# First full version of a graph-attention layer: layernorm and projection preamble, then a five-engine pipeline over adjacency tiles with two load slots and a four-deep score ring

A Trainium2 kernel in raw Bass, reviewed for correctness before it was run.

## The reference

~~~python
import numpy as np
import jax
import jax.numpy as jnp
def _softmax(x, axis=-1):
    return jax.nn.softmax(x, axis=axis)
def _gelu(x):
    return jax.nn.gelu(x, approximate=True)
def _silu(x):
    return jax.nn.silu(x)
def _sigmoid(x):
    return jax.nn.sigmoid(x)
def _layernorm(x, axis=-1, eps=1e-5):
    m = jnp.mean(x, axis=axis, keepdims=True)
    v = jnp.var(x, axis=axis, keepdims=True)
    return (x - m) / jnp.sqrt(v + eps)
def _scatter_add(tgt, idx, src, axis=0):
    return tgt.at[idx].add(src)
def _segment_sum(src, seg, n):
    return jax.ops.segment_sum(src, seg, n)
kernel_name = 'mk_adj_preln_d1_adj_256_d006ec'
def setup_inputs(seed: int = 0):
    np.random.seed(seed)
    _w = jnp.asarray
    def _rec_inputs():
        import jax
        import jax.numpy as jnp
        _gk = jax.random.key(seed)
        x = -0.000929 + 1 * jax.random.normal(jax.random.fold_in(_gk, 1), (8192, 256), jnp.float32)
        _a = jax.random.bernoulli(jax.random.fold_in(_gk, 2), 0.00390625, (8192, 8192))
        _a = jnp.logical_or(_a, jnp.swapaxes(_a, -1, -2))
        _a = jnp.logical_or(_a, jnp.eye(8192, dtype=bool))
        _af = _a.astype(jnp.float32)
        _af = _af * jax.random.uniform(jax.random.fold_in(_gk, 3), (8192, 8192), jnp.float32, 0.05, 1)
        adj = _af
        return x, adj
    x, adj = _rec_inputs()
    def _L0_gnn_setup():
        import jax, jax.numpy as jnp
        import numpy as np
        N = 4096
        IN = 256
        H = 8
        D = 32
        ALPHA = 0.2
        key = jax.random.key(seed)
        ks = jax.random.split(key, 9)
        xav = lambda k, sh: jax.random.normal(k, sh, jnp.float32) * np.float32(np.sqrt(2.0 / (sh[0] + sh[-1])))
        return {'x': jax.random.normal(ks[0], (N, IN), jnp.float32), 'adj_matrix': jax.random.uniform(ks[1], (N, N), jnp.float32), 'W': xav(ks[2], (H * D, IN)), 'We': xav(ks[3], (H, 1)), 'be': jnp.zeros((H,), jnp.float32), 'a_src': xav(ks[4], (H, D)), 'a_dst': xav(ks[5], (H, D)), 'Wr': xav(ks[6], (H * D, IN)), 'br': jnp.zeros((H * D,), jnp.float32)}
    _L0_gnn_all = _L0_gnn_setup()
    _L0_gnn_in = {k: v for k, v in _L0_gnn_all.items() if k in ('W', 'We', 'be', 'a_src', 'a_dst', 'Wr', 'br', )}
    del _L0_gnn_all
    return {
        "x": x,
        "adj": adj,
        "L0_gnn_W": _L0_gnn_in["W"],
        "L0_gnn_We": _L0_gnn_in["We"],
        "L0_gnn_be": _L0_gnn_in["be"],
        "L0_gnn_a_src": _L0_gnn_in["a_src"],
        "L0_gnn_a_dst": _L0_gnn_in["a_dst"],
        "L0_gnn_Wr": _L0_gnn_in["Wr"],
        "L0_gnn_br": _L0_gnn_in["br"],
    }
def reference(x, adj, L0_gnn_W, L0_gnn_We, L0_gnn_be, L0_gnn_a_src, L0_gnn_a_dst, L0_gnn_Wr, L0_gnn_br):
    import jax
    import jax.numpy as jnp
    def _L0_gnn_ref(x, adj_matrix, W, We, be, a_src, a_dst, Wr, br):
        import jax, jax.numpy as jnp
        import numpy as np
        N = 4096
        IN = 256
        H = 8
        D = 32
        ALPHA = 0.2
        n = x.shape[0]
        h = (x @ W.T).reshape(n, H, D)
        s_src = jnp.einsum('nhd,hd->nh', h, a_src)
        s_dst = jnp.einsum('nhd,hd->nh', h, a_dst)
        attn = s_src[:, None, :] + s_dst[None, :, :]
        attn = attn + adj_matrix[:, :, None] * We[:, 0] + be
        mask = (adj_matrix > 0)[:, :, None]
        attn = jnp.where(mask, attn, -jnp.inf)
        attn = jax.nn.leaky_relu(attn, ALPHA)
        attn = jax.nn.softmax(attn, axis=1)
        h_out = jnp.einsum('ijh,jhd->ihd', attn, h).reshape(n, H * D)
        return h_out + x @ Wr.T + br
    h = jnp.maximum(_layernorm(x, axis=-1), 0.0)
    x = x + _L0_gnn_ref(h, adj, L0_gnn_W, L0_gnn_We, L0_gnn_be, L0_gnn_a_src, L0_gnn_a_dst, L0_gnn_Wr, L0_gnn_br)
    return x
_drawn_inputs = setup_inputs
def setup_inputs(seed=0):
    import zlib
    import numpy as np
    out = dict(_drawn_inputs(seed))
    spreads = {'L0_gnn_be': (0.0, 0.8), 'L0_gnn_br': (0.0, 0.1)}
    factors = {'L0_gnn_We': 4.996, 'L0_gnn_a_src': 3.188}
    for name, (base, spread) in spreads.items():
        noise = np.random.default_rng([zlib.crc32(name.encode()), seed]).standard_normal(out[name].shape)
        drawn = base * np.exp(spread * noise) if base else spread * noise
        out[name] = jnp.asarray(drawn.astype(out[name].dtype))
    for name, factor in factors.items():
        out[name] = (out[name] * factor).astype(out[name].dtype)
    return out
~~~

## The kernel

A first version; none has passed the check yet.

The kernel normalises x, projects it through W, Wr and the two attention vectors, and stores per-node tables in DRAM. It then walks the 8192x8192 adjacency in steps of 1024 rows by 256 columns. Each step masks and transposes the tile, forms leaky-ReLU scores per head as a linear part plus a ReLU part, exponentiates, and accumulates weighted sums and denominators in five PSUM banks. Loads are double-buffered, the mask and transpose of the next step run during the current one, the adds are split between VectorE and GpSimd, and ScalarE runs each exp two heads behind its relu.

~~~python
import concourse.bass as bass
from concourse import mybir
from contextlib import ExitStack
F32 = mybir.dt.float32
BF16 = mybir.dt.bfloat16
I32 = mybir.dt.int32
ALU = mybir.AluOpType
ACT = mybir.ActivationFunctionType
AX = mybir.AxisListType
RMAX = bass.bass_isa.ReduceOp.max
P = 128
N, C = 8192, 256
H, D = 8, 32
CK = C // P
SLOPE = 0.2
EPS = 1e-5
T = N // P
IB = 1024
NIB = N // IB
NI = IB // P
JT = 2
JC = JT * P
NQ = N // JC
SLOTS = 2
RING = 4
U = H
POOL_ADD = (1, 2, 4, 5, 7)
NPA = len(POOL_ADD)
LAG = 2
HW = D + 1
HX = H * HW + H
BIG = 2.0 ** 100
TINY = 2.0 ** -70
LO, HI = 1e-30, 1e25
PER_BANK = 512 // HW
BLOCKS = NI * H
OBANKS = -(-BLOCKS // PER_BANK)
def gat_layer(nc, x, adj, W, We, be, a_src, a_dst, Wr, br, out):
    ctx = ExitStack()
    with ctx:
        def sb(name, shape, dt=F32):
            return ctx.enter_context(nc.sbuf_tensor(name, shape, dt))
        def sem(name):
            return ctx.enter_context(nc.semaphore(name))
        table_dram = nc.dram_tensor("table_dram", [N, HX], F32).ap()
        resid_dram = nc.dram_tensor("resid_dram", [N, C], F32).ap()
        ssrc_dram = nc.dram_tensor("ssrc_dram", [H, N], F32).ap()
        raw = sb("raw", [P, SLOTS, NI, JC])
        pen = sb("pen", [P, NI, JC], BF16)
        adjT = sb("adjT", [P, 2, 2, JT, IB])
        zs = sb("zs", [P, RING, JT, IB])
        ps = sb("ps", [P, RING, JT, IB])
        srow = sb("srow", [P, 2, H, IB])
        table = sb("table", [P, SLOTS, JT, HX])
        resid = sb("resid", [P, NI, C])
        result = sb("result", [P, NI, C])
        rsum = sb("rsum", [P, BLOCKS])
        inlo = sb("inlo", [P, BLOCKS])
        inrange = sb("inrange", [P, BLOCKS])
        fine = sb("fine", [P, BLOCKS])
        eye = sb("eye", [P, P])
        zeros = sb("zeros", [P, 512], BF16)
        w_all = sb("w_all", [P, H])
        w_mag = sb("w_mag", [P, H])
        w_abs = sb("w_abs", [P, H])
        w_sgn = sb("w_sgn", [P, H])
        w_neg = sb("w_neg", [P, H], I32)
        be_all = sb("be_all", [P, H])
        br_all = sb("br_all", [P, C])
        smax = sb("smax", [P, 2 * H])
        smax_all = sb("smax_all", [P, 2 * H])
        most = sb("most", [P, H])
        most_be = sb("most_be", [P, H])
        most_relu = sb("most_relu", [P, H])
        shift = sb("shift", [P, H])
        xs = srow[:, :, :, :].rearrange("p a h i -> p (a h i)").rearrange("p (t c) -> p t c", c=C)
        pool = ps[:, :, :, :].rearrange("p s j i -> p (s j i)")
        used = [0]
        def part(n):
            used[0] += n
            assert used[0] <= RING * JT * IB
            return pool[:, used[0] - n:used[0]]
        wsb = part(2 * CK * C).rearrange("p (m o k) -> p m o k", m=2, o=CK)
        amat = part(CK * 2 * H).rearrange("p (o m) -> p o m", o=CK)
        acol = part(CK * 2).rearrange("p (o m) -> p o m", o=CK)
        wall = part(CK * (2 * C + 2 * H)).rearrange("p (k n) -> p k n", k=CK)
        stats = part(T * 6).rearrange("p (t s) -> p t s", s=6)
        mv = part(T * 2).rearrange("p (t s) -> p t s", s=2)
        rstd = part(T)
        nmr = part(T)
        xn = part(2 * C).rearrange("p (s c) -> p s c", s=2)
        xb = part(2 * C).rearrange("p (s c) -> p s c", s=2)
        hnT = part(2 * CK * P).rearrange("p (s k i) -> p s k i", s=2, k=CK)
        tt = part(2 * H).rearrange("p (s h) -> p s h", s=2)
        et = part(2 * H).rearrange("p (s h) -> p s h", s=2)
        tab = part(2 * HX).rearrange("p (s n) -> p s n", s=2)
        rs = part(2 * C).rearrange("p (s c) -> p s c", s=2)
        ssT = part(2 * P).rearrange("p (s c) -> p s c", s=2)
        banks = [ctx.enter_context(nc.psum_tensor(f"bank{i}", [P, 512], F32)) for i in range(8)]
        OB, TB = banks[:OBANKS], banks[OBANKS:OBANKS + 2]
        flip, projA, projB = banks[0:2], banks[2:4], banks[4:6]
        consts_ready = sem("consts_ready")
        eye_zero = sem("eye_zero")
        amat_zero = sem("amat_zero")
        w_here = sem("w_here")
        small_here = sem("small_here")
        x_here = sem("x_here")
        amat_ready = sem("amat_ready")
        wsgn_step = sem("wsgn_step")
        wT_done = sem("wT_done")
        wT_kept = sem("wT_kept")
        stat_done = sem("stat_done")
        aggr_done = sem("aggr_done")
        rstd_done = sem("rstd_done")
        norm_ready = sem("norm_ready")
        xn_ready = sem("xn_ready")
        xb_ready = sem("xb_ready")
        xn_free = sem("xn_free")
        flip_done = sem("flip_done")
        hnT_ready = sem("hnT_ready")
        proj_done = sem("proj_done")
        proj_read = sem("proj_read")
        t_ready = sem("t_ready")
        et_ready = sem("et_ready")
        tab_ready = sem("tab_ready")
        stored = sem("stored")
        smax_step = sem("smax_step")
        smax_ready = sem("smax_ready")
        smax_spread = sem("smax_spread")
        shift_step = sem("shift_step")
        shift_ready = sem("shift_ready")
        step_here = [sem(f"step_here{s}") for s in range(SLOTS)]
        step_free = sem("step_free")
        pen_ready = sem("pen_ready")
        masked = sem("masked")
        tb_filled = sem("tb_filled")
        tb_free = sem("tb_free")
        folded = sem("folded")
        srow_here = [sem(f"srow_here{b}") for b in range(2)]
        resid_here = sem("resid_here")
        z_ready = sem("z_ready")
        relu_ready = sem("relu_ready")
        sum_dve = sem("sum_dve")
        sum_pool = sem("sum_pool")
        p_ready = sem("p_ready")
        p_free = sem("p_free")
        acc_free = sem("acc_free")
        rsum_ready = sem("rsum_ready")
        scaled = sem("scaled")
        result_ready = sem("result_ready")
        range_step = sem("range_step")
        out_done = sem("out_done")
        def block_ap(b):
            return OB[b // PER_BANK][:, (b % PER_BANK) * HW:(b % PER_BANK + 1) * HW]
        def bank_blocks(k):
            return PER_BANK * k, min(BLOCKS, PER_BANK * (k + 1))
        def blocks_of_rows():
            return
        block = ctx.enter_context(nc.Block())
        @block.sync
        def _(sp):
            sp.dma_start(wsb[:, 0], W.rearrange("(o p) k -> p o k", p=P)).then_inc(w_here, 16)
            sp.dma_start(wsb[:, 1], Wr.rearrange("(o p) k -> p o k", p=P)).then_inc(w_here, 16)
            sp.dma_start(acol[:, :, 0], a_dst.rearrange("(o g) d -> (g d) o", o=CK),
                         allow_slow_non_contiguous=True).then_inc(small_here, 16)
            sp.dma_start(acol[:, :, 1], a_src.rearrange("(o g) d -> (g d) o", o=CK),
                         allow_slow_non_contiguous=True).then_inc(small_here, 16)
            sp.dma_start(w_all[:, :], We.rearrange("h a -> a h").partition_broadcast(P)).then_inc(small_here, 16)
            sp.dma_start(be_all[:, :], be.partition_broadcast(P)).then_inc(small_here, 16)
            sp.dma_start(br_all[:, :], br.partition_broadcast(P)).then_inc(small_here, 16)
            for g in range(8):
                n = T // 8
                sp.dma_start(xs[:, g * n:(g + 1) * n, :],
                             x[g * n * P:(g + 1) * n * P, :].rearrange("(t p) c -> p t c", p=P)).then_inc(x_here, 16)
            with sp.Fori(0, T // 2) as it:
                for k in range(2):
                    t = it * 2 + k
                    sp.wait_ge(tab_ready, t + 1)
                    sp.dma_start(table_dram[bass.ds(t * P, P), :], tab[:, k, :]).then_inc(stored, 16)
                    sp.dma_start(resid_dram[bass.ds(t * P, P), :], rs[:, k, :]).then_inc(stored, 16)
                    sp.dma_start(ssrc_dram[:, bass.ds(t * P, P)], ssT[0:H, k, :]).then_inc(stored, 16)
            sp.wait_ge(stored, 16 * 3 * T)
            def load(ib, jq, q, s):
                sp.wait_ge(step_free, q + 1)
                sp.dma_start(raw[:, s], adj[bass.ds(ib * IB, IB), bass.ds(jq * JC, JC)]
                             .rearrange("(n p) j -> p n j", p=P)).then_inc(step_here[s], 16)
                sp.dma_start(table[:, s], table_dram[bass.ds(jq * JC, JC), :]
                             .rearrange("(n p) c -> p n c", p=P)).then_inc(step_here[s], 16)
            with sp.Fori(0, NIB) as ib:
                with sp.Fori(0, NQ // SLOTS) as it:
                    for s in range(SLOTS):
                        load(ib, it * SLOTS + s, ib * NQ + it * SLOTS + s, s)
            load(0, 0, NIB * NQ, 0)
            sp.wait_ge(out_done, 16 * NIB)
        @block.gpsimd
        def _(gp):
            gp.memset(eye[:, :], 0.0).then_inc(eye_zero, 1)
            gp.memset(zeros[:, :], 0.0).then_inc(consts_ready, 1)
            gp.memset(amat[:, :, :], 0.0).then_inc(amat_zero, 1)
            gp.wait_ge(eye_zero, 1)
            gp.affine_select(out=eye[:, :], in_=eye[:, :], compare_op=ALU.not_equal, fill=1.0, base=0,
                             pattern=[[-1, P]], channel_multiplier=1).then_inc(consts_ready, 1)
            gp.wait_ge(x_here, 16 * 8)
            gp.wait_ge(small_here, 16 * 5)
            with gp.Fori(0, T // 2) as it:
                for k in range(2):
                    t = it * 2 + k
                    gp.wait_ge(proj_read, t + 1)
                    gp.tensor_tensor(xb[:, k, :], xs[:, bass.ds(t, 1), :].rearrange("p a c -> p (a c)"),
                                     br_all[:, :], ALU.add).then_inc(xb_ready, 1)
            gp.wait_ge(smax_ready, 1)
            gp.partition_all_reduce(smax_all[:, :], smax[:, :], P, RMAX).then_inc(smax_spread, 1)
            def mask(q, s):
                gp.wait_ge(pen_ready, q + 1)
                gp.tensor_tensor(raw[:, s], raw[:, s], pen[:, :, :], ALU.add).then_inc(masked, 1)
            gp.sem_inc(sum_pool, NPA)
            mask(0, 0)
            with gp.Fori(0, NIB * NQ // SLOTS) as g:
                for s in range(SLOTS):
                    for h in range(H):
                        if h == 0:
                            mask(g * SLOTS + s + 1, (s + 1) % SLOTS)
                        if h in POOL_ADD:
                            w = s * U + h
                            gp.wait_ge(relu_ready, g * (SLOTS * U) + w + 1)
                            gp.tensor_tensor(ps[:, w % RING], zs[:, w % RING], ps[:, w % RING], ALU.add)\
                              .then_inc(sum_pool, 1)
        @block.scalar
        def _(act):
            act.wait_ge(wT_done, 1)
            for k in range(CK):
                nc.scalar.activation(wall[:, k, 0:C], flip[0][:, k * C:(k + 1) * C], ACT.Copy)
                nc.scalar.activation(wall[:, k, C + 2 * H:], flip[1][:, k * C:(k + 1) * C], ACT.Copy)
                nc.scalar.activation(wall[:, k, C:C + 2 * H], projA[0][:, k * 2 * H:(k + 1) * 2 * H],
                                     ACT.Copy).then_inc(wT_kept, 1)
            act.wait_ge(rstd_done, 1)
            nc.scalar.activation(rstd[:, :], nmr[:, :], ACT.Sqrt).then_inc(rstd_done, 1)
            act.wait_ge(norm_ready, 1)
            with act.Fori(0, T // 2) as it:
                for k in range(2):
                    t = it * 2 + k
                    act.wait_ge(xn_free, t + 1)
                    act.wait_ge(norm_ready, 1)
                    nc.scalar.activation(xn[:, k, :], xs[:, bass.ds(t, 1), :].rearrange("p a c -> p (a c)"),
                                         ACT.Relu, bias=nmr[:, bass.ds(t, 1)],
                                         scale=rstd[:, bass.ds(t, 1)]).then_inc(xn_ready, 1)
                    act.wait_ge(proj_read, t + 1)
                    act.wait_ge(flip_done, t + 1)
                    nc.scalar.activation(hnT[:, k], flip[k][:, 0:C].rearrange("p (k i) -> p k i", k=CK),
                                         ACT.Copy).then_inc(hnT_ready, 1)
                    act.wait_ge(t_ready, t + 1)
                    nc.scalar.activation(et[:, k, :], tt[:, k, :], ACT.Exp, scale=SLOPE).then_inc(et_ready, 1)
            act.wait_ge(stored, 16 * 3 * T)
            act.wait_ge(xn_ready, T)
            act.wait_ge(xb_ready, T)
            def load_srow(ib, b):
                act.dma_start(srow[:, b], ssrc_dram[:, bass.ds(ib * IB, IB)].partition_broadcast(P))\
                   .then_inc(srow_here[b], 16)
            load_srow(0, 0)
            act.wait_ge(shift_ready, 1)
            def relu(u, w):
                s, h = w // U, w % U
                act.wait_ge(p_free, u + 1)
                act.wait_ge(z_ready, u + 1)
                for j in range(JT):
                    ins = nc.scalar.activation(ps[:, w % RING, j], zs[:, w % RING, j], ACT.Relu, scale=(1.0 - SLOPE) / SLOPE,
                                               bias=table[:, s, j, H * HW + h:H * HW + h + 1])
                ins.then_inc(relu_ready, 1)
            def exp(g, w):
                s, h = w // U, w % U
                q = g * SLOTS + s
                if h in POOL_ADD:
                    act.wait_ge(sum_pool, q * NPA + sum(m <= h for m in POOL_ADD) + NPA)
                else:
                    act.wait_ge(sum_dve, q * (U - NPA) + h + 1 - sum(m <= h for m in POOL_ADD))
                nc.scalar.activation(ps[:, w % RING], ps[:, w % RING], ACT.Exp, bias=shift[:, h:h + 1])\
                  .then_inc(p_ready, 1)
            with act.Fori(0, NIB // 2) as io:
                for b in range(2):
                    ib = io * 2 + b
                    load_srow((ib + 1) % NIB if b else ib + 1, 1 - b)
                    act.dma_start(resid[:, :, :], resid_dram[bass.ds(ib * IB, IB), :]
                                  .rearrange("(n p) c -> p n c", p=P)).then_inc(resid_here, 16)
                    with act.Fori(0, NQ // SLOTS) as it:
                        g = ib * (NQ // SLOTS) + it
                        for w in range(SLOTS * U):
                            relu(g * (SLOTS * U) + w, w)
                            if w >= LAG:
                                exp(g, w - LAG)
                        for w in range(SLOTS * U - LAG, SLOTS * U):
                            exp(g, w)
                    act.wait_ge(result_ready, ib + 1)
                    act.dma_start(out[bass.ds(ib * IB, IB), :].rearrange("(n p) c -> p n c", p=P),
                                  result[:, :, :]).then_inc(out_done, 16)
        @block.vector
        def _(dve):
            v = nc.vector
            dve.sem_inc(proj_read, 2)
            dve.sem_inc(tb_free, 2)
            dve.sem_inc(acc_free, 1)
            v.memset(fine[:, :], 1.0)
            v.memset(smax[:, :], -3.0e38).then_inc(smax_step, 1)
            dve.wait_ge(small_here, 16 * 5)
            dve.wait_ge(amat_zero, 1)
            for o in range(CK):
                for g in range(P // D):
                    for m in range(2):
                        h = o * (P // D) + g
                        ins = v.tensor_copy(amat[g * D:(g + 1) * D, o, m * H + h:m * H + h + 1],
                                            acol[g * D:(g + 1) * D, o, m:m + 1])
            ins.then_inc(amat_ready, 1)
            v.tensor_scalar(w_neg[:, :], w_all[:, :], 0.0, None, ALU.is_lt)
            v.tensor_scalar(w_sgn[:, :], w_all[:, :], 0.0, 2.0 * SLOPE, ALU.is_ge, ALU.mult)
            v.scalar_tensor_tensor(w_abs[:, :], w_all[:, :], -1.0, w_all[:, :], ALU.mult, ALU.max)\
             .then_inc(wsgn_step, 1)
            dve.wait_ge(wsgn_step, 1)
            v.tensor_scalar(w_mag[:, :], w_abs[:, :], TINY, None, ALU.max).then_inc(wsgn_step, 1)
            dve.wait_ge(wsgn_step, 2)
            v.scalar_tensor_tensor(w_all[:, :], w_sgn[:, :], -SLOPE, w_mag[:, :], ALU.add, ALU.mult)\
             .then_inc(wsgn_step, 1)
            dve.wait_ge(x_here, 16 * 8)
            for t in range(T):
                v.bn_stats(stats[:, t, :], xs[:, t, :]).then_inc(stat_done, 1)
            for t in range(T):
                dve.wait_ge(stat_done, t + 1)
                v.bn_aggr(mv[:, t, :], stats[:, t, :]).then_inc(aggr_done, 1)
            dve.wait_ge(aggr_done, T)
            v.tensor_scalar(nmr[:, :], mv[:, :, 1], EPS, None, ALU.add).then_inc(rstd_done, 1)
            dve.wait_ge(rstd_done, 2)
            v.reciprocal(rstd[:, :], rstd[:, :]).then_inc(rstd_done, 1)
            dve.wait_ge(rstd_done, 3)
            v.scalar_tensor_tensor(nmr[:, :], mv[:, :, 0], -1.0, rstd[:, :], ALU.mult, ALU.mult)\
             .then_inc(norm_ready, 1)
            with dve.Fori(0, T // 2) as it:
                for k in range(2):
                    t = it * 2 + k
                    dve.wait_ge(proj_done, t + 1)
                    dve.wait_ge(stored, 16 * 3 * t)
                    dve.wait_ge(xb_ready, t + 1)
                    dve.wait_ge(smax_step, t + 1)
                    v.tensor_tensor(tt[:, k, :], projA[k][:, C:C + H], be_all[:, :], ALU.add).then_inc(t_ready, 1)
                    v.tensor_tensor(smax[:, :], projA[k][:, C:C + 2 * H], smax[:, :], ALU.max).then_inc(smax_step, 1)
                    v.tensor_scalar(ssT[0:H, k, :], projB[k][0:H, C:C + P], SLOPE, None, ALU.mult)
                    dve.wait_ge(t_ready, t + 1)
                    v.tensor_scalar(tab[:, k, H * HW:], tt[:, k, :], 1.0 - SLOPE, None, ALU.mult)
                    dve.wait_ge(et_ready, t + 1)
                    heads = tab[:, k, 0:H * HW].rearrange("p (h d) -> p h d", h=H)
                    v.tensor_tensor(heads[:, :, 0:D], projA[k][:, 0:C].rearrange("p (h d) -> p h d", h=H),
                                    et[:, k, :].unsqueeze(2).to_broadcast([P, H, D]), ALU.mult)
                    v.tensor_copy(heads[:, :, D], et[:, k, :])
                    v.tensor_tensor(rs[:, k, :], projB[k][:, 0:C], xb[:, k, :], ALU.add).then_inc(tab_ready, 1)
                    dve.wait_ge(tab_ready, t + 1)
                    dve.sem_inc(proj_read, 1)
            dve.wait_ge(smax_step, T + 1)
            dve.sem_inc(smax_ready, 1)
            dve.wait_ge(smax_spread, 1)
            v.tensor_tensor(most[:, :], smax_all[:, 0:H], smax_all[:, H:], ALU.add).then_inc(shift_step, 1)
            dve.wait_ge(shift_step, 1)
            v.tensor_tensor(most_be[:, :], most[:, :], be_all[:, :], ALU.add).then_inc(shift_step, 1)
            dve.wait_ge(shift_step, 2)
            v.tensor_scalar(most_relu[:, :], most_be[:, :], 0.0, SLOPE - 1.0, ALU.max, ALU.mult).then_inc(shift_step, 1)
            dve.wait_ge(shift_step, 3)
            v.scalar_tensor_tensor(shift[:, :], smax_all[:, H:], -SLOPE, most_relu[:, :], ALU.mult, ALU.add)\
             .then_inc(shift_ready, 1)
            dve.wait_ge(wsgn_step, 3)
            which = [v.value_load(w_neg[0:1, h:h + 1], min_val=0, max_val=1) for h in range(H)]
            def penalise(q, s, n):
                dve.wait_ge(step_here[s], n)
                dve.wait_ge(masked, q)
                v.tensor_scalar(pen[:, :, :], raw[:, s], 0.0, -BIG, ALU.is_le, ALU.mult).then_inc(pen_ready, 1)
            def take_sum(g, w):
                dve.wait_ge(relu_ready, g * (SLOTS * U) + w + 1)
                v.tensor_tensor(ps[:, w % RING], zs[:, w % RING], ps[:, w % RING], ALU.add).then_inc(sum_dve, 1)
            def keep(f, a, n):
                dve.wait_ge(tb_filled, f + 1)
                j, half = n // 2, n % 2
                at = slice(half * 512, half * 512 + 512)
                v.tensor_copy(adjT[:, a, 0, j, at], TB[n % 2][:, :]).then_inc(tb_free, 1)
            def fold(q, a):
                dve.wait_ge(tb_free, (q + 1) * (2 * JT) + 2)
                v.scalar_tensor_tensor(adjT[:, a, 1], adjT[:, a, 0], -1.0, adjT[:, a, 0], ALU.mult, ALU.max)\
                 .then_inc(folded, 1)
            penalise(0, 0, 32)
            for n in range(2 * JT):
                keep(n, 0, n)
            fold(0, 0)
            with dve.Fori(0, NIB // 2) as io:
                for b in range(2):
                    ib = io * 2 + b
                    with dve.Fori(0, NQ // SLOTS) as it:
                        g = ib * (NQ // SLOTS) + it
                        for s in range(SLOTS):
                            dve.wait_ge(srow_here[b], io * 16 + 16)
                            penalise(g * SLOTS + s + 1, (s + 1) % SLOTS, (g + (s + 1) // SLOTS + 1) * 32)
                            dve.wait_ge(folded, g * SLOTS + s + 1)
                            for h in range(H):
                                w = s * U + h
                                q = g * SLOTS + s
                                last = (h - RING) % U
                                if last in POOL_ADD:
                                    n = sum(m <= last for m in POOL_ADD)
                                    dve.wait_ge(sum_pool, q * NPA + n + (NPA if h >= RING else 0))
                                v.scalar_tensor_tensor(
                                    zs[:, w % RING],
                                    adjT[:, s % 2, bass.ds(which[h], 1)].rearrange("p a j i -> p (a j) i"),
                                    w_all[:, h:h + 1],
                                    srow[:, b, h, :].unsqueeze(1).to_broadcast([P, JT, IB]),
                                    ALU.mult, ALU.add).then_inc(z_ready, 1)
                                if h >= RING:
                                    n = h - RING
                                    keep((q + 1) * (2 * JT) + n, (s + 1) % 2, n)
                                if h and h - 1 not in POOL_ADD:
                                    take_sum(g, w - 1)
                                if h == U - 1 and h not in POOL_ADD:
                                    take_sum(g, w)
                            fold(g * SLOTS + s + 1, (s + 1) % 2)
                    dve.wait_ge(p_free, (ib + 1) * (NQ * U) + RING)
                    dve.wait_ge(result_ready, ib)
                    for k in range(OBANKS):
                        lo, hi = bank_blocks(k)
                        acc = OB[k][:, 0:(hi - lo) * HW].rearrange("p (b w) -> p b w", w=HW)
                        v.reciprocal(rsum[:, lo:hi], acc[:, :, D]).then_inc(rsum_ready, 1)
                    dve.wait_ge(out_done, ib * 16)
                    for k in range(OBANKS):
                        lo, hi = bank_blocks(k)
                        acc = OB[k][:, 0:(hi - lo) * HW].rearrange("p (b w) -> p b w", w=HW)
                        dve.wait_ge(rsum_ready, ib * OBANKS + k + 1)
                        ins = v.tensor_tensor(
                            result[:, :, :].rearrange("p n (h d) -> p (n h) d", h=H)[:, lo:hi, :],
                            acc[:, :, 0:D],
                            rsum[:, lo:hi].unsqueeze(2).to_broadcast([P, hi - lo, D]), ALU.mult)
                        ins.then_inc(scaled, 1)
                    dve.wait_ge(scaled, (ib + 1) * OBANKS)
                    dve.sem_inc(acc_free, 1)
                    dve.wait_ge(resid_here, (ib + 1) * 16)
                    v.tensor_tensor(result[:, :, :], result[:, :, :], resid[:, :, :], ALU.add)\
                     .then_inc(result_ready, 1)
                    dve.wait_ge(range_step, ib * 3)
                    v.tensor_scalar(inlo[:, :], rsum[:, :], HI, None, ALU.is_le).then_inc(range_step, 1)
                    dve.wait_ge(range_step, ib * 3 + 1)
                    v.scalar_tensor_tensor(inrange[:, :], rsum[:, :], LO, inlo[:, :], ALU.is_ge, ALU.mult)\
                     .then_inc(range_step, 1)
                    dve.wait_ge(range_step, ib * 3 + 2)
                    v.tensor_tensor(fine[:, :], fine[:, :], inrange[:, :], ALU.mult).then_inc(range_step, 1)
        @block.tensor
        def _(pe):
            mm = nc.tensor.matmul
            pe.sem_inc(xn_free, 2)
            pe.sem_inc(step_free, SLOTS)
            pe.sem_inc(p_free, RING)
            pe.wait_ge(consts_ready, 2)
            pe.wait_ge(w_here, 32)
            for m in range(2):
                for k in range(CK):
                    for o in range(CK):
                        nc.tensor.transpose(flip[m][:, k * C + o * P:k * C + (o + 1) * P],
                                            wsb[:, m, o, k * P:(k + 1) * P], eye[:, :])
            pe.wait_ge(amat_ready, 1)
            for k in range(CK):
                for o in range(CK):
                    ins = mm(projA[0][:, k * 2 * H:(k + 1) * 2 * H], wsb[:, 0, o, k * P:(k + 1) * P],
                             amat[:, o, :], start=(o == 0), stop=(o == CK - 1))
            ins.then_inc(wT_done, 1)
            pe.wait_ge(wT_kept, CK)
            with pe.Fori(0, T // 2) as it:
                for k in range(2):
                    t = it * 2 + k
                    pe.wait_ge(xn_ready, t + 1)
                    for c in range(CK):
                        ins = nc.tensor.transpose(flip[k][:, c * P:(c + 1) * P], xn[:, k, c * P:(c + 1) * P],
                                                  eye[:, :])
                    ins.then_inc(flip_done, 1)
                    pe.wait_ge(flip_done, t + 1)
                    pe.sem_inc(xn_free, 1)
                    pe.wait_ge(hnT_ready, t + 1)
                    pe.wait_ge(proj_read, t + 1)
                    for c in range(CK):
                        mm(projA[k][:, 0:C + 2 * H], hnT[:, k, c, :], wall[:, c, 0:C + 2 * H],
                           start=(c == 0), stop=(c == CK - 1))
                    for c in range(CK):
                        mm(projB[k][:, 0:C], hnT[:, k, c, :], wall[:, c, C + 2 * H:],
                           start=(c == 0), stop=(c == CK - 1))
                    for c in range(CK):
                        ins = mm(projB[k][0:H, C:C + P], wall[:, c, C + H:C + 2 * H], hnT[:, k, c, :],
                                 start=(c == 0), stop=(c == CK - 1))
                    ins.then_inc(proj_done, 1)
            def flip_half(q, s, n):
                j, half = n // 2, n % 2
                pe.wait_ge(tb_free, q * (2 * JT) + n + 1)
                for c in range(4):
                    ins = nc.tensor.transpose(TB[n % 2][:, c * P:(c + 1) * P],
                                              raw[:, s, half * 4 + c, j * P:(j + 1) * P], eye[:, :])
                ins.then_inc(tb_filled, 1)
            pe.wait_ge(tab_ready, T)
            pe.wait_ge(masked, 1)
            for n in range(2 * JT):
                flip_half(0, 0, n)
            with pe.Fori(0, NIB) as ib:
                pe.wait_ge(acc_free, ib + 1)
                for k in range(OBANKS):
                    mm(OB[k][:, :], zeros[:, 0:P], zeros[:, :], start=True, stop=False, skip_group_check=True)
                with pe.Fori(0, NQ // SLOTS) as it:
                    g = ib * (NQ // SLOTS) + it
                    for s in range(SLOTS):
                        q = g * SLOTS + s
                        pe.wait_ge(masked, q + 2)
                        for h in range(H):
                            w = s * U + h
                            if h < 2 * JT:
                                flip_half(q + 1, (s + 1) % SLOTS, h)
                            pe.wait_ge(p_ready, g * (SLOTS * U) + w + 1)
                            for j in range(JT):
                                for n in range(NI):
                                    ins = mm(block_ap(n * H + h), ps[:, w % RING, j, n * P:(n + 1) * P],
                                             table[:, s, j, h * HW:(h + 1) * HW], start=False, stop=False,
                                             skip_group_check=True)
                            ins.then_inc(p_free, 1)
                        pe.wait_ge(p_free, q * U + U + RING)
                        pe.sem_inc(step_free, 1)
_INS = ['x', 'adj', 'L0_gnn_W', 'L0_gnn_We', 'L0_gnn_be', 'L0_gnn_a_src', 'L0_gnn_a_dst', 'L0_gnn_Wr', 'L0_gnn_br']
_OUTS = [((N, C), 'float32')]
def kernel(**inputs):
    import numpy as _np
    import concourse.bacc as _bacc
    from concourse import mybir as _mybir
    from concourse.bass_utils import run_bass_kernel_spmd as _run
    nc = _bacc.Bacc("TRN2", target_bir_lowering=False, num_devices=1)
    arrays, args = {}, []
    for name in _INS:
        a = _np.ascontiguousarray(inputs[name])
        arrays[f"in_{name}_dram"] = a
        args.append(nc.dram_tensor(f"in_{name}_dram", a.shape, _mybir.dt.from_np(a.dtype), kind="ExternalInput").ap())
    for i, (shape, dtype) in enumerate(_OUTS):
        dt = _mybir.dt.from_np(_np.dtype(dtype))
        args.append(nc.dram_tensor(f"out_{i}_dram", shape, dt, kind="ExternalOutput").ap())
    gat_layer(nc, *args)
    r = _run(nc, [arrays], core_ids=[0])
    return r.results[0]["out_0_dram"]
~~~

## The check

The check is the build for the chip, then a run in the instruction-level simulator with its race detector on. The run must end, and the outputs must be finite and agree with the reference within bounds. The ways it can end:

A. it passes
B. a data race: two accesses to the same memory (SBUF, PSUM or DRAM) that nothing orders, a PSUM bank conflict among them
C. a semaphore race: a wait that different increments can meet, or an increment or clear that is not ordered with a wait and can change what the wait sees
D. deadlock or hang: instructions wait on each other for ever, whether the build finds the cycle, the simulator stops, or the run times out
E. NaN or inf turns up in an output or on the way
F. wrong values: finite, but they differ from the reference by more than the check allows
G. a read of memory that was never written or still holds another tile's data, or an access out of bounds
H. the build refuses the kernel: no space, an operand or instruction that the hardware rules do not allow, or a check of the builder such as low-precision accumulation
I. the chip stops the program with an error

## The review, before the run

**Space.** SBUF adds up to about 209,088 bytes per partition, under the roughly 208 KiB that the Trainium skill's SBUF page gives as usable. The `part()` pool takes 5636 of 8192 floats. OB uses banks 0–4 and TB uses banks 5–6.

**Preamble.** `stored` is waited at `16 * 3 * t`, when only the DMAs of steps below t have been issued, so partial sums cannot satisfy it. `rstd_done` passes DVE, ACT, DVE in a strict chain. `proj_read` starts at 2, which covers the two copies of `projA`, `projB`, `hnT` and `xb`. `xn_free` covers `xn`. `flip[k]` is rewritten only after `xn_ready`, which follows ACT's older copy out of it. `xs` shares memory with `srow`, and ACT waits on `xn_ready`, `xb_ready` and `stored` before it loads there. No cycle found.

**Numerics.** 0.2·t + 0.8·relu(t) is split correctly between `zs`, the relu bias and `et`. The penalty −2^100 stays negative for either sign of We through `fold` and `which`. Shift bounds the exponent.

**PSUM.** OB is cleared by a full-bank zero matmul and then accumulated with `start=False`. TB alternates under `tb_free`/`tb_filled`: flip f needs keep f−2.

**Ring counts.** `p_free` starts at 4, so relu u needs matmul group u−4. `sum_pool` starts at 5. The z waits `q*NPA + n (+NPA)` and the exp waits `+NPA` name the right adds. DVE's own adds (heads 0, 3, 6) precede the z that reuses their slot.

**Load slots against the look-ahead.** This is the place that deserves the least trust.
- SP waits `step_free >= q + 1` before it loads step q. The count is 2 plus completed steps, so load 2 needs step 0 complete.
- PE completes step 0 only after `pe.wait_ge(p_free, q * U + U + RING)`. That needs all eight heads, so it needs exp(6) and exp(7).
- ACT's order is `relu(g * (SLOTS * U) + w, w)` and then `exp(g, w - LAG)`, with w running across both slots. So exp(6) stands behind relu(8), and exp(7) behind relu(9).
- relu(8) waits `z_ready >= 9`, which is head 0 of step 1.
- At s=1, DVE runs `penalise(g * SLOTS + s + 1, ...)` before any z of step 1. With g=0 this is `penalise(2, 0, 64)`, waiting for `step_here[0] >= 64`. Load 0 gives only 32. The rest comes from load 2.

The cycle closes: load 2 → step 0 complete → exp(6) → relu(8) → z of step 1 → `penalise(2)` → load 2.

The expected resting state is:
- SP waits for `step_free` 3, and it holds 2.
- DVE waits for `step_here[0]` 64, and it holds 32.
- ACT waits for `z_ready` 9, and it holds 8.
- PE waits for `p_ready` 7, and it holds 6.
- GpSimd, in `mask(2, 0)`, waits for `pen_ready` 3, and it holds 2.

No other initial credit breaks the cycle: `step_free` gets exactly SLOTS. ACT drains its lag only after w=15, so the s=0 to s=1 boundary has no flush. The first eight heads run freely: keeps 4–7 need flips whose preceding exps (0 to 2) ACT reaches by relu(4).

**Could something fail earlier?** Same-engine read-after-write pairs carry semaphores (`t_ready`, `smax_step`, `wsgn_step`, `tb_free`). `table` and `raw` reads follow `step_here` through `z_ready`, `pen_ready` and `masked`. The residual doubt is the build: the shape of `We.rearrange("h a -> a h").partition_broadcast(P)` against `[P, H]`, and `(ib + 1) % NIB` on a loop register.

Chances: A 2%, B 4%, C 2%, D 83%, E 1%, F 2%, G 1%, H 4%, I 1%.

Forecast: D.

## The result

The version failed with a data race.

~~~text
RaceCondition: Single-core race (core 0)
WRITE(zs) without proper synchronization with prior op READ(zs) which is DVE instruction #616, but this WRITE is only synchronized with DVE instructions through #614.
Prior Instruction I-1204 : DVE TensorTensor wait:S[relu_ready]>=R[DVE_tmp_1201] out=[dt.float32@ps_set:[[8192, 128], [1, 2048]]] in=[dt.float32@zs_set:[[8192, 128], [1, 2048]], dt.float32@ps_set:[[8192, 128], [1, 2048]]] op=AluOpType.add  update:S[sum_dve]++1
Current Instruction I-1222 : DVE TensorScalarPtr out=[dt.float32@zs_set:[[8192, 128], [1, 2048]]] in=[dt.float32@adjT_set:R[DVE_tmp_1227][[8192, 128], [1, 2048]], dt.float32@w_all_set+4:[[8, 128], [1, 1]], dt.float32@srow_set+4096:[[16384, 128], [0, 2], [1, 1024]]] op0=AluOpType.mult reverse0=False op1=AluOpType.add reverse1=False apply_transpose=False is_tensor_scalar_addr=False is_scalar_tensor_tensor=True is_tensor_tensor_scan=False negate_second_output=False  update:S[z_ready]++1
~~~

## The repair

A later version passed the same check. Against the failing version:

~~~diff
--- before.py
+++ after.py
@@ -21,11 +21,13 @@
 JT = 2
 JC = JT * P
 NQ = N // JC
-SLOTS = 2
+SLOTS = 4
+RAW = 2
 RING = 4
 U = H
 POOL_ADD = (1, 2, 4, 5, 7)
 NPA = len(POOL_ADD)
+NDA = H - NPA
 LAG = 2
 HW = D + 1
 HX = H * HW + H
@@ -45,7 +47,7 @@
         table_dram = nc.dram_tensor("table_dram", [N, HX], F32).ap()
         resid_dram = nc.dram_tensor("resid_dram", [N, C], F32).ap()
         ssrc_dram = nc.dram_tensor("ssrc_dram", [H, N], F32).ap()
-        raw = sb("raw", [P, SLOTS, NI, JC])
+        raw = sb("raw", [P, RAW, NI, JC])
         pen = sb("pen", [P, NI, JC], BF16)
         adjT = sb("adjT", [P, 2, 2, JT, IB])
         zs = sb("zs", [P, RING, JT, IB])
@@ -66,7 +68,6 @@
         w_sgn = sb("w_sgn", [P, H])
         w_neg = sb("w_neg", [P, H], I32)
         be_all = sb("be_all", [P, H])
-        br_all = sb("br_all", [P, C])
         smax = sb("smax", [P, 2 * H])
         smax_all = sb("smax_all", [P, 2 * H])
         most = sb("most", [P, H])
@@ -84,6 +85,7 @@
         amat = part(CK * 2 * H).rearrange("p (o m) -> p o m", o=CK)
         acol = part(CK * 2).rearrange("p (o m) -> p o m", o=CK)
         wall = part(CK * (2 * C + 2 * H)).rearrange("p (k n) -> p k n", k=CK)
+        br_all = part(C)
         stats = part(T * 6).rearrange("p (t s) -> p t s", s=6)
         mv = part(T * 2).rearrange("p (t s) -> p t s", s=2)
         rstd = part(T)
@@ -129,7 +131,8 @@
         smax_spread = sem("smax_spread")
         shift_step = sem("shift_step")
         shift_ready = sem("shift_ready")
-        step_here = [sem(f"step_here{s}") for s in range(SLOTS)]
+        adj_here = [sem(f"adj_here{s}") for s in range(RAW)]
+        table_here = [sem(f"table_here{s}") for s in range(SLOTS)]
         step_free = sem("step_free")
         pen_ready = sem("pen_ready")
         masked = sem("masked")
@@ -180,17 +183,22 @@
                     sp.dma_start(resid_dram[bass.ds(t * P, P), :], rs[:, k, :]).then_inc(stored, 16)
                     sp.dma_start(ssrc_dram[:, bass.ds(t * P, P)], ssT[0:H, k, :]).then_inc(stored, 16)
             sp.wait_ge(stored, 16 * 3 * T)
-            def load(ib, jq, q, s):
+            def load_adj(ib, jq, q, s):
+                sp.wait_ge(tb_filled, (q + 1) * (2 * JT))
+                sp.dma_start(raw[:, s % RAW], adj[bass.ds(ib * IB, IB), bass.ds(jq * JC, JC)]
+                             .rearrange("(n p) j -> p n j", p=P)).then_inc(adj_here[s % RAW], 16)
+            def load_table(jq, q, s):
                 sp.wait_ge(step_free, q + 1)
-                sp.dma_start(raw[:, s], adj[bass.ds(ib * IB, IB), bass.ds(jq * JC, JC)]
-                             .rearrange("(n p) j -> p n j", p=P)).then_inc(step_here[s], 16)
                 sp.dma_start(table[:, s], table_dram[bass.ds(jq * JC, JC), :]
-                             .rearrange("(n p) c -> p n c", p=P)).then_inc(step_here[s], 16)
+                             .rearrange("(n p) c -> p n c", p=P)).then_inc(table_here[s], 16)
             with sp.Fori(0, NIB) as ib:
                 with sp.Fori(0, NQ // SLOTS) as it:
                     for s in range(SLOTS):
-                        load(ib, it * SLOTS + s, ib * NQ + it * SLOTS + s, s)
-            load(0, 0, NIB * NQ, 0)
+                        load_adj(ib, it * SLOTS + s, ib * NQ + it * SLOTS + s, s)
+                        load_table(it * SLOTS + s, ib * NQ + it * SLOTS + s, s)
+            load_adj(0, 0, NIB * NQ, 0)
+            sp.wait_ge(adj_here[0], (NIB * NQ // RAW + 1) * 16)
+            sp.wait_ge(srow_here[0], (NIB // 2 + 1) * 16)
             sp.wait_ge(out_done, 16 * NIB)
         @block.gpsimd
         def _(gp):
@@ -212,7 +220,7 @@
             gp.partition_all_reduce(smax_all[:, :], smax[:, :], P, RMAX).then_inc(smax_spread, 1)
             def mask(q, s):
                 gp.wait_ge(pen_ready, q + 1)
-                gp.tensor_tensor(raw[:, s], raw[:, s], pen[:, :, :], ALU.add).then_inc(masked, 1)
+                gp.tensor_tensor(raw[:, s % RAW], raw[:, s % RAW], pen[:, :, :], ALU.add).then_inc(masked, 1)
             gp.sem_inc(sum_pool, NPA)
             mask(0, 0)
             with gp.Fori(0, NIB * NQ // SLOTS) as g:
@@ -258,9 +266,11 @@
                    .then_inc(srow_here[b], 16)
             load_srow(0, 0)
             act.wait_ge(shift_ready, 1)
-            def relu(u, w):
+            def relu(g, u, w):
                 s, h = w // U, w % U
                 act.wait_ge(p_free, u + 1)
+                if h == 0:
+                    act.wait_ge(table_here[s], g * 16 + 16)
                 act.wait_ge(z_ready, u + 1)
                 for j in range(JT):
                     ins = nc.scalar.activation(ps[:, w % RING, j], zs[:, w % RING, j], ACT.Relu, scale=(1.0 - SLOPE) / SLOPE,
@@ -272,7 +282,7 @@
                 if h in POOL_ADD:
                     act.wait_ge(sum_pool, q * NPA + sum(m <= h for m in POOL_ADD) + NPA)
                 else:
-                    act.wait_ge(sum_dve, q * (U - NPA) + h + 1 - sum(m <= h for m in POOL_ADD))
+                    act.wait_ge(sum_dve, q * NDA + h + 1 - sum(m <= h for m in POOL_ADD) + NDA)
                 nc.scalar.activation(ps[:, w % RING], ps[:, w % RING], ACT.Exp, bias=shift[:, h:h + 1])\
                   .then_inc(p_ready, 1)
             with act.Fori(0, NIB // 2) as io:
@@ -284,7 +294,7 @@
                     with act.Fori(0, NQ // SLOTS) as it:
                         g = ib * (NQ // SLOTS) + it
                         for w in range(SLOTS * U):
-                            relu(g * (SLOTS * U) + w, w)
+                            relu(g, g * (SLOTS * U) + w, w)
                             if w >= LAG:
                                 exp(g, w - LAG)
                         for w in range(SLOTS * U - LAG, SLOTS * U):
@@ -298,6 +308,7 @@
             dve.sem_inc(proj_read, 2)
             dve.sem_inc(tb_free, 2)
             dve.sem_inc(acc_free, 1)
+            dve.sem_inc(sum_dve, NDA)
             v.memset(fine[:, :], 1.0)
             v.memset(smax[:, :], -3.0e38).then_inc(smax_step, 1)
             dve.wait_ge(small_here, 16 * 5)
@@ -365,14 +376,14 @@
             dve.wait_ge(wsgn_step, 3)
             which = [v.value_load(w_neg[0:1, h:h + 1], min_val=0, max_val=1) for h in range(H)]
             def penalise(q, s, n):
-                dve.wait_ge(step_here[s], n)
+                dve.wait_ge(adj_here[s % RAW], n)
                 dve.wait_ge(masked, q)
-                v.tensor_scalar(pen[:, :, :], raw[:, s], 0.0, -BIG, ALU.is_le, ALU.mult).then_inc(pen_ready, 1)
+                v.tensor_scalar(pen[:, :, :], raw[:, s % RAW], 0.0, -BIG, ALU.is_le, ALU.mult).then_inc(pen_ready, 1)
             def take_sum(g, w):
                 dve.wait_ge(relu_ready, g * (SLOTS * U) + w + 1)
                 v.tensor_tensor(ps[:, w % RING], zs[:, w % RING], ps[:, w % RING], ALU.add).then_inc(sum_dve, 1)
             def keep(f, a, n):
-                dve.wait_ge(tb_filled, f + 1)
+                dve.wait_ge(tb_filled, f + 1 + RAW * 2 * JT)
                 j, half = n // 2, n % 2
                 at = slice(half * 512, half * 512 + 512)
                 v.tensor_copy(adjT[:, a, 0, j, at], TB[n % 2][:, :]).then_inc(tb_free, 1)
@@ -380,7 +391,7 @@
                 dve.wait_ge(tb_free, (q + 1) * (2 * JT) + 2)
                 v.scalar_tensor_tensor(adjT[:, a, 1], adjT[:, a, 0], -1.0, adjT[:, a, 0], ALU.mult, ALU.max)\
                  .then_inc(folded, 1)
-            penalise(0, 0, 32)
+            penalise(0, 0, 16)
             for n in range(2 * JT):
                 keep(n, 0, n)
             fold(0, 0)
@@ -391,15 +402,18 @@
                         g = ib * (NQ // SLOTS) + it
                         for s in range(SLOTS):
                             dve.wait_ge(srow_here[b], io * 16 + 16)
-                            penalise(g * SLOTS + s + 1, (s + 1) % SLOTS, (g + (s + 1) // SLOTS + 1) * 32)
+                            penalise(g * SLOTS + s + 1, (s + 1) % SLOTS,
+                                     (g * SLOTS + s + 1 - (s + 1) % RAW) * (16 // RAW) + 16)
                             dve.wait_ge(folded, g * SLOTS + s + 1)
                             for h in range(H):
                                 w = s * U + h
                                 q = g * SLOTS + s
                                 last = (h - RING) % U
+                                n = sum(m <= last for m in POOL_ADD)
                                 if last in POOL_ADD:
-                                    n = sum(m <= last for m in POOL_ADD)
                                     dve.wait_ge(sum_pool, q * NPA + n + (NPA if h >= RING else 0))
+                                else:
+                                    dve.wait_ge(sum_dve, q * NDA + last + 1 - n + (NDA if h >= RING else 0))
                                 v.scalar_tensor_tensor(
                                     zs[:, w % RING],
                                     adjT[:, s % 2, bass.ds(which[h], 1)].rearrange("p a j i -> p (a j) i"),
@@ -408,6 +422,7 @@
                                     ALU.mult, ALU.add).then_inc(z_ready, 1)
                                 if h >= RING:
                                     n = h - RING
+                                    dve.wait_ge(z_ready, q * U)
                                     keep((q + 1) * (2 * JT) + n, (s + 1) % 2, n)
                                 if h and h - 1 not in POOL_ADD:
                                     take_sum(g, w - 1)
@@ -447,6 +462,7 @@
             mm = nc.tensor.matmul
             pe.sem_inc(xn_free, 2)
             pe.sem_inc(step_free, SLOTS)
+            pe.sem_inc(tb_filled, RAW * 2 * JT)
             pe.sem_inc(p_free, RING)
             pe.wait_ge(consts_ready, 2)
             pe.wait_ge(w_here, 32)
@@ -489,7 +505,7 @@
                 pe.wait_ge(tb_free, q * (2 * JT) + n + 1)
                 for c in range(4):
                     ins = nc.tensor.transpose(TB[n % 2][:, c * P:(c + 1) * P],
-                                              raw[:, s, half * 4 + c, j * P:(j + 1) * P], eye[:, :])
+                                              raw[:, s % RAW, half * 4 + c, j * P:(j + 1) * P], eye[:, :])
                 ins.then_inc(tb_filled, 1)
             pe.wait_ge(tab_ready, T)
             pe.wait_ge(masked, 1)
~~~

## Which parts matter

Each of these was run through the same check:

- only the part of the repair at lines 24 to 48 (from `SLOTS = 2`) of the failing version: was refused by the build ("AssertionError: ran out of SBUF while allocating tensor br_all (dt.float32[128, 256]); need 1024B, have 672B (base=228672, top=229344) /   line 538, in kernel: gat_layer(nc, *args) /   line 71, in gat_layer: br_all = sb("br_all", [P, C])")
- the repair without its part at lines 375 to 394 (from `dve.wait_ge(tb_filled, f + 1)`) of the failing version: deadlocked ("DeadlockException: Deadlock detected! / simulate(): machine quiescent with 8 timeline(s) still parked — deadlock: /   core 0 I-1588: parked on SemWait { wait: SyncWait { sync_type: semaphore, id: 130, ant_name: Some("adj_here0"), wait_mode: sem_ge_imm, wait_value: Some(32), wait_reg: None }, receive_overhead_ns: 11 }")
- the repair without its part at lines 400 to 492 (from `if last in POOL_ADD:`) of the failing version: was refused by the build ("IndexError: index 2 for dimension 1 is out of range [0, 2) for [128, 2, 8, 256]. Note bass does not support negative indexing. /   line 548, in kernel: gat_layer(nc, *args) /   line 457, in gat_layer: @block.tensor")

## Why

**The fault.** `zs` is a ring of four slots, and head h writes slot h % 4. Before VectorE writes a slot again, the guard in front of the write waits only if GpSimd made the last add on it:

`if last in POOL_ADD:`

There is no other branch. Heads 0, 3 and 6 are added by VectorE itself in `take_sum`, which reads `zs` and increments `sum_dve`. Only ScalarE's `exp` waits on `sum_dve`. The z that reuses the slot does not.

**How the message comes about.** The write has `w_all_set+4` and `srow_set+4096` (4 × IB), so it is the z of head 4 with b=0, in slot 0. Its predecessor on that slot is head 0, added by `take_sum(g, 0)`.

VectorE's compute instructions, leaving out waits, `sem_inc` and `value_load`:

| Section | Instructions | Running total |
|---|---|---|
| memsets | 2 | 2 |
| `amat` copies | 16 | 18 |
| We preparation | 5 | 23 |
| `bn_stats`, `bn_aggr` | 128 | 151 |
| rstd and `nmr` | 3 | 154 |
| projection loop, 64 × 7 | 448 | 602 |
| shift | 4 | 606 |
| `penalise`, four `keep`, `fold` | 6 | 612 |
| loop's `penalise` | 1 | 613 |

Then z0 is 614, z1 is 615, `take_sum` of head 0 is 616, z2 is 617, z3 is 618 and z4 is 619. This agrees with the tool's 616 and 614, so the race is in the first step of the first trip.

The figure "through #614" also follows. `take_sum` waits for `relu_ready` 1, and that relu waited for `z_ready` 1, which is z0. Afterwards z3 waits for `sum_pool` 5, which is only GpSimd's starting credit. Nothing before z4 proves that 616 has finished reading.

By the same reading, z7 against the add of head 3 is also unordered (not run). Head 6 was covered: the next step waits on `folded`, and that `fold` is issued after the add of head 6.

**What removes it.** Three lines belong together:
- The new `else: dve.wait_ge(sum_dve, q * NDA + last + 1 - n + (NDA if h >= RING else 0))`.
- The credit `dve.sem_inc(sum_dve, NDA)`.
- The `+ NDA` in `exp`, which compensates for that credit.

For z4 of step 0 the wait is 0 + 0 + 1 − 0 + 3 = 4, which is the credit of 3 plus the first add. For z7 it is 5, the credit plus two adds. For z2 of step 1 it is 6. Each awaited add is issued earlier on VectorE, so the wait cannot block itself. It waits for the reader's own increment, so it orders the accesses and does not merely silence the check.

**What has nothing to do with it.** `SLOTS = 4`, `RAW`, the split into `adj_here` and `table_here`, the `tb_filled` credit and the closing waits on SP concern loading. They also open the cycle that the review describes, because raw loads now follow the flips and not the completed step. That cycle holds when the failing code is traced, but it lies in step 1, after the race, and no run shows it. Moving `br_all` makes room.

The added `dve.wait_ge(z_ready, q * U)` before `keep` looks already implied by the `relu_ready` wait for head 0 of the same step. No run decides whether it was needed.

**What the runs of parts settle.** None isolates the `sum_dve` wait.
- The part at lines 24 to 48 alone ran out of SBUF at `br_all`.
- The repair without lines 400 to 492 lost the `else`, but also kept `raw[:, s, ...]` in `flip_half`, and the build refused index 2.
- The repair without lines 375 to 394 kept the literal `penalise(0, 0, 32)`. `adj_here0` then holds only 16, because load 2 needs flips that need that very penalty. That deadlock comes from the mixture and does not confirm the review's cycle.

The `sum_dve` lines alone in the failing version should pass this race and then stop on the review's cycle (not run).

## On a chip

Nothing shown ran this on a chip, and harm looks unlikely here: the add of head 0 is followed by z2 and z3 before z4 writes, and the VectorE page of the Trainium skill describes a pipeline drain between VectorE instructions, though it adds that an instruction that is not held starts earlier, and by its rule these, which all start at partition 0, are not held. That page also warns that the drain is no guarantee of visibility and measures stale reads between adjacent instructions, but those are reads after writes, not this write after a read.

## The review in hindsight

The review looked at the exact pair and closed it with the wrong argument: "DVE's own adds (heads 0, 3, 6) precede the z that reuses their slot." Program order on one engine was taken for synchronisation.

Its later check, "Same-engine read-after-write pairs carry semaphores", covered only reads after writes, so a same-engine write after a read was not asked about there.

The code showed it before any run. The guard `if last in POOL_ADD:` has no counterpart for the three VectorE heads, and `sum_dve` is waited on only in `exp`. Elsewhere the kernel waits on VectorE's own semaphores, as in `dve.wait_ge(tab_ready, t + 1)` and `dve.wait_ge(folded, g * SLOTS + s + 1)`. Asking which wait before z4 proves the add of head 0 finished finds none: the one that reaches furthest in VectorE's own stream, `relu_ready` 1, covers it only through z0.

The deadlock it forecast follows from the code, and the repair reworks the loads in a way that opens it. But it sits in step 1, behind `penalise(2, 0, 64)`, while the race is at head 4 of step 0. The section "Could something fail earlier?" was the right question, left unfinished.

## What to carry to other kernels

When a ring slot is released by different engines for different items, list every item and name the wait that proves its last reader finished, including items read by the engine that overwrites the slot. The race detector does not accept program order on VectorE as ordering a write after an earlier read; it wants, before the write, an explicit drain or a wait that leads back to an increment by the reader or, as "through #614" suggests, by a later compute instruction on that engine. After finding one fault deep in a loop, trace the steps before it with the same care, because the first failure is what the check reports.
